# A change to a kernel

A Trainium2 kernel in raw Bass. Each change is traced through the code before it is run; then its result is given, and at the end why.

## The inputs

From the reference program:

~~~python
kernel_name = 'mk_gnn_resnorm_d4_gnn_r32_83a416'
~~~

The reference program's inputs, by name, type and shape:

~~~text
x: float32 [50000, 128]
src: int32 [50000]
dst: int32 [50000]
edge_attr_64: float32 [50000, 64]
edge_type_100: int32 [50000]
L0_gnn_W: float32 [128, 256]
L0_gnn_b: float32 [128]
L1_gnn_W_edge: float32 [192, 128]
L1_gnn_b_edge: float32 [128]
L1_gnn_W_mlp: float32 [256, 128]
L1_gnn_b_mlp: float32 [128]
L2_gnn_basis_weights: float32 [4, 128, 128]
L2_gnn_coefficients: float32 [100, 4]
L2_gnn_loop_weight: float32 [128, 128]
L3_gnn_W: float32 [128, 128]
L3_gnn_att_src: float32 [4, 32]
L3_gnn_att_dst: float32 [4, 32]
L3_gnn_bias: float32 [128]
L3_gnn_bn_gamma: float32 [128]
L3_gnn_bn_beta: float32 [128]
L3_gnn_ln_gamma: float32 [128]
L3_gnn_ln_beta: float32 [128]
L3_gnn_res_W: float32 [128, 128]
L3_gnn_res_b: float32 [128]
L3_gnn_bnres_gamma: float32 [128]
L3_gnn_bnres_beta: float32 [128]
~~~

## The kernel

This version passes the check below. Parts that the changes do not touch are left out, as marked.

~~~python
import concourse.bass as bass
from concourse import mybir
from contextlib import ExitStack
N = 50000
F = 128
P = 128
K = 4
CH = P * K
NCH = -(-N // CH)
NP = NCH * CH
LAST = N - (NCH - 1) * CH
LO = 512
HI = NP // LO
# ... lines 14 to 17 left out
NBASE = 4
EF = 64
SLOTS = 8
# ... lines 21 to 29 left out
def run_chunks(eng, *stages):
    most = max(lag for _, lag in stages)
    head = 1 + -(-most // SLOTS)
    whole = NCH // SLOTS
    def steps(ts):
        for t in ts:
            for work, lag in stages:
                c = t - lag
                if 0 <= c < NCH:
                    work(c, c // SLOTS, c % SLOTS)
    steps(range(head * SLOTS))
    with eng.Fori(head, whole) as i:
        for v in range(SLOTS):
            for work, lag in stages:
                q = i + (v - lag) // SLOTS
                work(i * SLOTS + (v - lag), q, (v - lag) % SLOTS)
    steps(range(whole * SLOTS, NCH + most))
def reused(c, n):
    return not (isinstance(c, int) and c < n)
class Room:
# ... lines 50 to 52 left out
    def sb(self, name, shape, dt=fp32):
        return self.ctx.enter_context(self.nc.sbuf_tensor(f"{self.tag}_{name}", shape, dt))
    def ps(self, name, shape=(P, 512)):
        return self.ctx.enter_context(self.nc.psum_tensor(f"{self.tag}_ps_{name}", list(shape), fp32))
    def sem(self, name):
        self.used.append(self.nc.alloc_semaphore(f"{self.tag}_{name}"))
        return self.used[-1]
# ... lines 60 to 75 left out
def prepare(nc, D, S):
    with ExitStack() as ctx:
# ... lines 78 to 93 left out
        s_store = r.sem("store")
# ... lines 95 to 113 left out
        def _(dve):
# ... lines 115 to 117 left out
            dve.tensor_scalar(gate[:, :], keep[:, :], -1.0, BIG, ALU.add, ALU.mult).then_inc(s_keep, 1)
# ... lines 119 to 129 left out
        def _(pool):
# ... lines 131 to 134 left out
            pool.memset(S["ones"][:, :], 1.0).then_inc(s_id, 1)
            pool.memset(S["eps"][:, :], EPS).then_inc(s_id, 1)
            pool.memset(S["ident"][:, :], 0.0).then_inc(s_id, 1)
            pool.wait_ge(s_id, 5)
            pool.affine_select(out=S["ident"][:, :], in_=S["ident"][:, :], compare_op=ALU.not_equal, fill=1.0,
                               base=0, pattern=[[-1, P]], channel_multiplier=1).then_inc(s_id, 1)
            pool.affine_select(out=S["head"][:, :], in_=S["ones"][:, 0:H], compare_op=ALU.is_ge, fill=0.0,
                               base=0, pattern=[[-HC, H]], channel_multiplier=1).then_inc(s_id, 1)
            pool.affine_select(out=S["head_first"][:, :], in_=S["ones"][:, 0:H], compare_op=ALU.is_equal, fill=0.0,
# ... lines 144 to 147 left out
            pool.affine_select(out=S["before"][:, :], in_=S["ones"][:, 0:P], compare_op=ALU.is_gt, fill=0.0,
                               base=0, pattern=[[1, P]], channel_multiplier=-1).then_inc(s_id, 1)
def edge_sum_rows(nc, D, S):
    with ExitStack() as ctx:
# ... lines 152 to 165 left out
        deg = r.sb("deg", [HI, LO])
        ps_src = [r.ps(f"src{i}") for i in range(2)]
        ps_out = [r.ps(f"out{i}") for i in range(2)]
        ps_count = r.ps("count")
        ps_off = r.ps("off")
# ... lines 171 to 173 left out
        s_store = r.sems("store")
        s_turned = r.sem("turned")
        s_scan = r.sem("scan")
        s_back = r.sem("back")
# ... lines 178 to 182 left out
        s_deg = r.sem("deg")
# ... lines 184 to 186 left out
        def _(sp):
            def load_idx(c, q, u):
# ... lines 189 to 197 left out
            def store(c, q, u):
# ... lines 199 to 201 left out
            run_chunks(sp, (load_idx, 0), (load_keep, 1), (store, 5))
# ... lines 203 to 206 left out
            sp.dma_start(D["deg"].rearrange("(h l) -> h l", l=LO), deg[:, :]).then_inc(s_idx[0], 16)
# ... lines 208 to 217 left out
        def _(pe):
            def turn(c, q, u):
# ... lines 220 to 223 left out
                for k in range(K):
                    ins = pe.transpose(bank[:, k, :], src[:, u, k * F:(k + 1) * F], S["ident"][:, :])
# ... lines 226 to 234 left out
            def back(c, q, u):
                pe.wait_ge(s_scan, c + 1)
                if reused(c, 2):
                    pe.wait_ge(s_out, c - 1)
                cols = run[:, u, :].rearrange("f (p k) -> f k p", k=K)
                for k in range(K):
                    ins = pe.transpose(ps_out[u % 2][:, k * F:(k + 1) * F], cols[:, k, :], S["ident"][:, :])
                ins.then_inc(s_back, 1)
            run_chunks(pe, (turn, 0), (tally, 1), (back, 1))
# ... lines 244 to 246 left out
        def _(dve):
# ... lines 248 to 255 left out
            def scan(c, q, u):
                dve.wait_ge(s_turned, c + 1)
                dve.wait_ge(s_keep[u], 16 * (q + 1))
                if reused(c, SLOTS):
                    dve.wait_ge(s_back, c - SLOTS + 1)
# ... lines 261 to 264 left out
                dve.tensor_tensor_scan(run[:, u, :], keep[:, u, :], ps_src[u % 2][:, :], carry, ALU.mult, ALU.add).then_inc(s_scan, 1)
# ... lines 266 to 269 left out
            dve.tensor_tensor_scan(cum[:, :], S["ones"][0:HI, :], count[:, :], 0.0, ALU.mult, ALU.add).then_inc(s_cnt, 1)
            dve.tensor_scalar(deg[:, :], count[:, :], 1.0, None, ALU.max).then_inc(s_deg, 1)
# ... lines 272 to 275 left out
            dve.tensor_scalar(last[:, :], cum[:, :], before_me[:, 0:1], -1.0 - NP, ALU.add, ALU.add).then_inc(s_cnt, 1)
            dve.wait_ge(s_cnt, 5)
            dve.tensor_tensor(cum[:, :], last[:, :], has[:, :], ALU.mult).then_inc(s_cnt, 1)
            dve.wait_ge(s_cnt, 6)
            dve.tensor_scalar(index[:, :], cum[:, :], float(NP), None, ALU.add).then_inc(s_deg, 1)
        @block.scalar
        def _(act):
            def leave(c, q, u):
                act.wait_ge(s_back, c + 1)
# ... lines 285 to 290 left out
        ins = dve.bn_stats(stats[:, k * 6:(k + 1) * 6], x[:, k * F:(k + 1) * F])
# ... lines 292 to 295 left out
        ins = dve.bn_aggr(mv[:, k, :], stats[:, k * 6:(k + 1) * 6])
    return ins
def row_affine(act, out, x, scale, shift):
    for k in range(K):
        ins = act.activation(out[:, k * F:(k + 1) * F], x[:, k * F:(k + 1) * F], ACT.Identity,
                             bias=shift[:, k:k + 1], scale=scale[:, k:k + 1])
    return ins
def node_mean(nc, D, S):
    with ExitStack() as ctx:
# ... lines 305 to 311 stand in the diff
        mean = r.sb("mean", [P, 2, CH])
        x = r.sb("x", [P, SLOTS, CH])
        xT = r.sb("xT", [P, 2, CH])
        mT = r.sb("mT", [P, 2, CH])
        junk = r.sb("junk", [P, CH])
        ss = r.sb("ss", [P, SLOTS, K])
        nrm = r.sb("nrm", [P, SLOTS, K])
        rn = r.sb("rn", [P, SLOTS, K])
        y = r.sb("y", [P, SLOTS, CH])
        stats = r.sb("stats", [P, SLOTS, K * 6])
        mv = r.sb("mv", [P, SLOTS, K, 2])
        sd = r.sb("sd", [P, SLOTS, K])
# ... lines 324 to 333 stand in the diff
        s_idx = r.sems("idx")
        s_x = r.sems("x")
        s_deg = r.sems("deg")
        s_agg = r.sems("agg")
        s_store = r.sems("store")
        s_rd = r.sem("rd")
        s_mean = r.sem("mean")
# ... lines 341 to 346 stand in the diff
        s_y = r.sem("y")
        s_st = r.sem("st")
        s_mv = r.sem("mv")
        s_sd = r.sem("sd")
# ... lines 351 to 356 left out
        def _(sp):
            def load_idx(c, q, u):
# ... lines 359 to 362 left out
            def load_x(c, q, u):
                if reused(c, SLOTS):
                    sp.wait_ge(s_y, c - SLOTS + 1)
                sp.nop(nofuse=True)
                sp.dma_start(x[:, u, :], rows(D["x0"], c)).then_inc(s_x[u], 16)
                if reused(c, SLOTS):
                    sp.wait_ge(s_rd, c - SLOTS + 1)
                sp.nop(nofuse=True)
                sp.dma_start(deg[:, u, :], vec(D["deg"], c)).then_inc(s_deg[u], 16)
            def store(c, q, u):
# ... lines 373 to 379 stand in the diff
        def _(pool):
            def fetch(c, q, u):
                pool.wait_ge(s_idx[u], 16 * (q + 1))
                if reused(c, SLOTS):
# ... lines 384 to 387 left out
        def _(pe):
            pe.wait_ge(s_w, 32)
            for h in range(2):
                ins = pe.transpose(ps_x[0][:, h * F:(h + 1) * F], w[:, h * F:(h + 1) * F], S["ident"][:, :])
            ins.then_inc(s_wps, 1)
            def turn(c, q, u):
# ... lines 394 to 398 left out
                for k in range(K):
                    pe.transpose(ps_x[u % 2][:, k * P:(k + 1) * P], x[:, u, k * F:(k + 1) * F], S["ident"][:, :])
                pe.wait_ge(s_mean, c + 1)
                for k in range(K):
                    ins = pe.transpose(ps_m[u % 2][:, k * P:(k + 1) * P], mean[:, u % 2, k * F:(k + 1) * F], S["ident"][:, :])
                ins.then_inc(s_turned, 1)
# ... lines 405 to 422 stand in the diff
                act.wait_ge(s_turned, c + 1)
                if reused(c, 2):
                    act.wait_ge(s_mm, c - 1)
# ... lines 426 to 434 stand in the diff
                act.activation(nrm[:, u, :], ss[:, u, :], ACT.Sqrt).then_inc(s_nrm, 1)
            def deviation(c, q, u):
                act.wait_ge(s_mv, c + 1)
                act.activation(sd[:, u, :], mv[:, u, :, 1], ACT.Sqrt, bias=S["eps"][:, 0:1]).then_inc(s_sd, 1)
            def normalise(c, q, u):
                act.wait_ge(s_shift, c + 1)
# ... lines 441 to 454 stand in the diff
            def scale(c, q, u):
                dve.wait_ge(s_rd, c + 1)
                dve.wait_ge(s_agg[u], 16 * K * (q + 1))
                if reused(c, 2):
# ... lines 459 to 465 stand in the diff
                dve.reciprocal(rn[:, u, :], nrm[:, u, :]).then_inc(s_rn, 1)
            def inverse(c, q, u):
                dve.wait_ge(s_sd, c + 1)
                dve.reciprocal(rs[:, u, :], sd[:, u, :]).then_inc(s_rs, 1)
            def residual(c, q, u):
                dve.wait_ge(s_rn, 2 * c + 2)
                if reused(c, SLOTS):
# ... lines 473 to 479 stand in the diff
                dve.scalar_tensor_tensor(shift[:, u, :], mv[:, u, :, 0], -1.0, rs[:, u, :], ALU.mult, ALU.mult).then_inc(s_shift, 1)
            def statistics(c, q, u):
                dve.wait_ge(s_y, c + 1)
                row_stats(dve, y[:, u, :], stats[:, u, :]).then_inc(s_st, 1)
# ... lines 484 to 491 stand in the diff
        wd = r.sb("wd", [P, F])
        we = r.sb("we", [EF, F])
        b = r.sb("b", [P, 1])
# ... lines 495 to 506 left out
        hid = r.sb("hid", [P, 2, CH])
# ... lines 508 to 510 left out
        ps_d = [r.ps(f"d{i}") for i in range(2)]
        ps_f = [r.ps(f"f{i}") for i in range(2)]
        ps_h = [r.ps(f"h{i}") for i in range(2)]
        ps_o = r.ps("o")
        ps_c = r.ps("c")
        s_w = r.sem("w")
# ... lines 517 to 520 left out
        s_store = r.sems("store")
# ... lines 522 to 529 left out
        s_mm = r.sem("mm")
        s_hid = r.sem("hid")
        s_ef = r.sem("ef")
        s_scan = r.sem("scan")
        s_back = r.sem("back")
# ... lines 535 to 538 left out
        def _(sp):
            def load_idx(c, q, u):
# ... lines 541 to 558 left out
            def store(c, q, u):
# ... lines 560 to 566 left out
            run_chunks(sp, (load_idx, 0), (load_rest, 1), (store_coef, 4), (store, 5))
# ... lines 568 to 580 left out
        def _(dve):
# ... lines 582 to 586 left out
            def scan(c, q, u):
                dve.wait_ge(s_hid, c + 1)
                dve.tensor_tensor(ef[:, u % 2, :], dT[:, u, :], hid[:, u % 2, :], ALU.add).then_inc(s_ef, 1)
                dve.wait_ge(s_ef, c + 1)
                dve.wait_ge(s_gate[u], 16 * (q + 1))
                if reused(c, SLOTS):
                    dve.wait_ge(s_back, c - SLOTS + 1)
# ... lines 594 to 597 left out
                dve.tensor_tensor_scan(run[:, u, :], gate[:, u, :], ef[:, u % 2, :], carry, ALU.add, ALU.max).then_inc(s_scan, 1)
# ... lines 599 to 605 left out
        def _(pe):
            pe.wait_ge(s_w, 64)
            def turn(c, q, u):
# ... lines 609 to 613 left out
                for k in range(K):
                    pe.transpose(bank[:, k, :], diff[:, u % 2, k * F:(k + 1) * F], S["ident"][:, :])
                bank = ps_f[u % 2][0:EF, :].rearrange("f (p k) -> f k p", k=K)
                for k in range(K):
                    ins = pe.transpose(bank[:, k, :], feat[:, u, k * EF:(k + 1) * EF], S["ident"][:, :])
                ins.then_inc(s_turned, 1)
            def multiply(c, q, u):
                pe.wait_ge(s_T, c + 1)
                if reused(c, 2):
                    pe.wait_ge(s_hid, c - 1)
                pe.matmul(ps_h[u % 2][:, :], wd[:, :], dT[:, u, :], start=True, stop=False)
                pe.matmul(ps_h[u % 2][:, :], we[:, :], fT[:, u % 2, :], start=False, stop=True).then_inc(s_mm, 1)
            def back(c, q, u):
                pe.wait_ge(s_scan, c + 1)
                if reused(c, 1):
                    pe.wait_ge(s_out, c)
                cols = run[:, u, :].rearrange("f (p k) -> f k p", k=K)
                for k in range(K):
                    ins = pe.transpose(ps_o[:, k * F:(k + 1) * F], cols[:, k, :], S["ident"][:, :])
                ins.then_inc(s_back, 1)
# ... lines 634 to 641 left out
            run_chunks(pe, (turn, 0), (multiply, 1), (back, 2), (coefficients, 2))
        @block.scalar
        def _(act):
            act.dma_start(wd[:, :], D["L1_gnn_W_edge"][0:F, :]).then_inc(s_w, 16)
            act.dma_start(we[:, :], D["L1_gnn_W_edge"][F:F + EF, :]).then_inc(s_w, 16)
            act.dma_start(b[:, :], D["L1_gnn_b_edge"].unsqueeze(1)).then_inc(s_w, 16)
            act.dma_start(coef[:, :], D["L2_gnn_coefficients"]).then_inc(s_w, 16)
            act.wait_ge(s_w, 64)
            def copy(c, q, u):
# ... lines 651 to 653 left out
                if reused(c, 2):
                    act.wait_ge(s_mm, c - 1)
                act.activation(fT[:, u % 2, :], ps_f[u % 2][0:EF, :], ACT.Copy)
                act.activation(dT[:, u, :], ps_d[u % 2][:, :], ACT.Copy).then_inc(s_T, 1)
            def hidden(c, q, u):
                act.wait_ge(s_mm, c + 1)
                if reused(c, 2):
                    act.wait_ge(s_ef, c - 1)
                act.activation(hid[:, u % 2, :], ps_h[u % 2][:, :], ACT.Relu, bias=b[:, 0:1]).then_inc(s_hid, 1)
            def leave(c, q, u):
                act.wait_ge(s_back, c + 1)
                if reused(c, SLOTS):
                    act.wait_ge(s_store[u], 16 * q)
                act.activation(out[:, u, :], ps_o[:, :], ACT.Copy).then_inc(s_out, 1)
# ... lines 668 to 670 left out
                    act.wait_ge(s_coef_store[u], 16 * q)
                act.activation(edge_coef[:, u, :], ps_c[:, 0:K * NBASE], ACT.Copy).then_inc(s_coef_out, 1)
            run_chunks(act, (copy, 0), (hidden, 1), (leave, 2), (leave_coef, 2))
def node_mlp(nc, D, S):
# ... lines 675 to 681 stand in the diff
        xT = r.sb("xT", [P, 2, CH])
        mT = r.sb("mT", [P, 2, CH])
        hid = r.sb("hid", [P, 2, CH])
        y = r.sb("y", [P, SLOTS, CH])
        stats = r.sb("stats", [P, SLOTS, K * 6])
        mv = r.sb("mv", [P, SLOTS, K, 2])
        sd = r.sb("sd", [P, SLOTS, K])
        rs = r.sb("rs", [P, SLOTS, K])
        out = r.sb("out", [P, SLOTS, CH])
# ... lines 691 to 696 stand in the diff
        s_agg = r.sems("agg")
        s_store = r.sems("store")
        s_turned = r.sem("turned")
# ... lines 700 to 705 stand in the diff
        s_sd = r.sem("sd")
        s_rs = r.sem("rs")
        s_out = r.sem("out")
        ctx.callback(r.close)
        block = ctx.enter_context(nc.Block())
        @block.sync
        def _(sp):
            def load_idx(c, q, u):
# ... lines 714 to 717 left out
            def load_x(c, q, u):
                if reused(c, SLOTS):
                    sp.wait_ge(s_y, c - SLOTS + 1)
                sp.nop(nofuse=True)
                sp.dma_start(x[:, u, :], rows(D["x1"], c)).then_inc(s_x[u], 16)
            def store(c, q, u):
# ... lines 724 to 730 stand in the diff
        def _(pool):
            def fetch(c, q, u):
                pool.wait_ge(s_idx[u], 16 * (q + 1))
                if reused(c, SLOTS):
# ... lines 735 to 738 left out
        def _(pe):
            pe.wait_ge(s_w, 48)
            def turn(c, q, u):
# ... lines 742 to 744 left out
                for k in range(K):
                    pe.transpose(ps_x[u % 2][:, k * P:(k + 1) * P], x[:, u, k * F:(k + 1) * F], S["ident"][:, :])
                pe.wait_ge(s_agg[u], 16 * K * (q + 1))
                for k in range(K):
                    ins = pe.transpose(ps_m[u % 2][:, k * P:(k + 1) * P], agg[:, u, k * F:(k + 1) * F], S["ident"][:, :])
                ins.then_inc(s_turned, 1)
            def multiply(c, q, u):
# ... lines 752 to 769 stand in the diff
                    act.wait_ge(s_mm, c - 1)
# ... lines 771 to 790 stand in the diff
            def moments(c, q, u):
                dve.wait_ge(s_st, c + 1)
                row_moments(dve, stats[:, u, :], mv[:, u, :, :]).then_inc(s_mv, 1)
            def inverse(c, q, u):
                dve.wait_ge(s_sd, c + 1)
                dve.reciprocal(rs[:, u, :], sd[:, u, :]).then_inc(s_rs, 1)
            def normalise(c, q, u):
                dve.wait_ge(s_rs, c + 1)
                if reused(c, SLOTS):
                    dve.wait_ge(s_store[u], 16 * q)
                for k in range(K):
# ... lines 802 to 808 stand in the diff
        basis = r.sb("basis", [P, NBASE * F])
        idx = r.sb("idx", [P, SLOTS, K], i32)
        keep = r.sb("keep", [P, SLOTS, CH], bf16)
        coef = r.sb("coef", [P, SLOTS, K * NBASE])
        src = r.sb("src", [P, SLOTS, CH])
        xT = r.sb("xT", [P, 2, CH])
# ... lines 815 to 818 left out
        ps_x = r.ps("x")
        ps_y = [r.ps(f"y{k}") for k in range(K)]
        ps_m = [r.ps(f"m{i}") for i in range(2)]
        ps_o = r.ps("o")
        s_w = r.sem("w")
# ... lines 824 to 827 left out
        s_store = r.sems("store")
        s_turned = r.sem("turned")
        s_T = r.sem("T")
        s_mm = r.sem("mm")
# ... lines 832 to 834 left out
        s_mT = r.sem("mT")
        s_scan = r.sem("scan")
        s_back = r.sem("back")
# ... lines 838 to 841 left out
        def _(sp):
            def load_idx(c, q, u):
# ... lines 844 to 856 left out
            def store(c, q, u):
# ... lines 858 to 860 left out
            run_chunks(sp, (load_idx, 0), (load_rest, 1), (store, 7))
# ... lines 862 to 872 left out
        def _(pe):
            pe.wait_ge(s_w, 16 * NBASE)
            def turn(c, q, u):
# ... lines 876 to 878 left out
                for k in range(K):
                    ins = pe.transpose(ps_x[:, k * P:(k + 1) * P], src[:, u, k * F:(k + 1) * F], S["ident"][:, :])
                ins.then_inc(s_turned, 1)
            def multiply(c, q, u):
                pe.wait_ge(s_T, c + 1)
                for k in range(K):
                    if reused(c, 1):
                        pe.wait_ge(s_msg, K * (c - 1) + k + 1)
                    pe.matmul(ps_y[k][:, :], xT[:, u % 2, k * P:(k + 1) * P], basis[:, :], start=True, stop=True).then_inc(s_mm, 1)
            def turn_message(c, q, u):
# ... lines 889 to 892 left out
                for k in range(K):
                    ins = pe.transpose(bank[:, k, :], msg[:, u % 2, k * F:(k + 1) * F], S["ident"][:, :])
                ins.then_inc(s_mT, 1)
            def back(c, q, u):
                pe.wait_ge(s_scan, c + 1)
                if reused(c, 1):
                    pe.wait_ge(s_out, c)
                cols = run[:, u, :].rearrange("f (p k) -> f k p", k=K)
                for k in range(K):
                    ins = pe.transpose(ps_o[:, k * F:(k + 1) * F], cols[:, k, :], S["ident"][:, :])
                ins.then_inc(s_back, 1)
            run_chunks(pe, (turn, 0), (multiply, 1), (turn_message, 2), (back, 4))
        @block.scalar
        def _(act):
            for b in range(NBASE):
                act.dma_start(basis[:, b * F:(b + 1) * F], D["L2_gnn_basis_weights"][b, :, :]).then_inc(s_w, 16)
            def copy(c, q, u):
                act.wait_ge(s_turned, c + 1)
                if reused(c, 2):
                    act.wait_ge(s_mm, K * (c - 1))
                act.activation(xT[:, u % 2, :], ps_x[:, :], ACT.Copy).then_inc(s_T, 1)
            def first(c, q, u):
                act.wait_ge(s_coef[u], 16 * (q + 1))
                for k in range(K):
                    act.wait_ge(s_mm, K * c + k + 1)
                    if reused(c, 1):
                        act.wait_ge(s_part, 2 * K * (c - 1) + 2 * (k // 2) * 2 + k % 2 + 1)
                    act.activation(part[:, 0, k * F:(k + 1) * F], ps_y[k][:, 0:F], ACT.Copy,
                                   scale=coef[:, u, k * NBASE:k * NBASE + 1]).then_inc(s_first, 1)
            def leave(c, q, u):
                act.wait_ge(s_back, c + 1)
                if reused(c, SLOTS):
                    act.wait_ge(s_store[u], 16 * q)
                act.activation(out[:, u, :], ps_o[:, :], ACT.Copy).then_inc(s_out, 1)
            run_chunks(act, (copy, 0), (first, 1), (leave, 4))
        @block.vector
        def _(dve):
            def combine(c, q, u):
                for pair in range(K // 2):
                    for b in range(1, NBASE):
                        for k in (2 * pair, 2 * pair + 1):
# ... lines 934 to 941 left out
                            ins = dve.scalar_tensor_tensor(into, ps_y[k][:, b * F:(b + 1) * F],
                                                           coef[:, u, k * NBASE + b:k * NBASE + b + 1],
                                                           part[:, b - 1, f], ALU.mult, ALU.add)
                            ins.then_inc(s_msg if b == NBASE - 1 else s_part, 1)
            def scan(c, q, u):
                dve.wait_ge(s_mT, c + 1)
                dve.wait_ge(s_keep[u], 16 * (q + 1))
                if reused(c, SLOTS):
                    dve.wait_ge(s_back, c - SLOTS + 1)
# ... lines 951 to 954 left out
                dve.tensor_tensor_scan(run[:, u, :], keep[:, u, :], ps_m[u % 2][:, :], carry, ALU.mult, ALU.add).then_inc(s_scan, 1)
            run_chunks(dve, (combine, 1), (scan, 3))
def node_relations(nc, D, S):
    with ExitStack() as ctx:
# ... lines 959 to 966 left out
        deg = r.sb("deg", [P, SLOTS, K])
        sdeg = r.sb("sdeg", [P, SLOTS, K])
        rdeg = r.sb("rdeg", [P, SLOTS, K])
        agg = r.sb("agg", [P, SLOTS, CH])
        x = r.sb("x", [P, SLOTS, CH])
        xT = r.sb("xT", [P, 2, CH])
# ... lines 973 to 983 left out
        ps_o = [r.ps(f"o{i}") for i in range(2)]
# ... lines 985 to 987 left out
        s_w = r.sem("w")
# ... lines 989 to 995 left out
        s_deg = r.sems("deg")
        s_agg = r.sems("agg")
        s_store = r.sems("store")
        s_tab_store = r.sems("tab_store")
        s_sdeg = r.sem("sdeg")
        s_rdeg = r.sem("rdeg")
        s_turned = r.sem("turned")
        s_T = r.sem("T")
        s_mm = r.sem("mm")
        s_pre = r.sem("pre")
        s_y = r.sem("y")
# ... lines 1007 to 1021 left out
        def _(sp):
            def load_idx(c, q, u):
# ... lines 1024 to 1027 left out
            def load_x(c, q, u):
                if reused(c, SLOTS):
                    sp.wait_ge(s_y, c - SLOTS + 1)
# ... lines 1031 to 1035 left out
                sp.dma_start(deg[:, u, :], vec(D["deg"], c)).then_inc(s_deg[u], 16)
            def store(c, q, u):
# ... lines 1038 to 1059 left out
        def _(pe):
            pe.wait_ge(s_w, 80)
            pe.transpose(ps_h[0][:, 0:P], w[:, :], S["ident"][:, :]).then_inc(s_wps, 1)
# ... lines 1063 to 1065 left out
            def turn(c, q, u):
# ... lines 1067 to 1072 left out
            def multiply(c, q, u):
# ... lines 1074 to 1079 left out
                ins.then_inc(s_mm, 1)
# ... lines 1081 to 1105 left out
        def _(act):
            act.dma_start(loop[:, :], D["L2_gnn_loop_weight"]).then_inc(s_w, 16)
            act.dma_start(w[:, :], D["L3_gnn_W"]).then_inc(s_w, 16)
            act.dma_start(S["res_w"][:, :], D["L3_gnn_res_W"]).then_inc(s_w, 16)
            act.dma_start(att[:, 0:1], D["L3_gnn_att_src"].rearrange("h c -> (h c)").unsqueeze(1)).then_inc(s_w, 16)
            act.dma_start(att[:, 1:2], D["L3_gnn_att_dst"].rearrange("h c -> (h c)").unsqueeze(1)).then_inc(s_w, 16)
            act.wait_ge(s_wps, 1)
            act.activation(wT[:, :], ps_h[0][:, 0:P], ACT.Copy).then_inc(s_wT, 1)
            act.wait_ge(s_w, 80)
# ... lines 1115 to 1117 left out
            def root(c, q, u):
# ... lines 1119 to 1121 left out
                act.activation(sdeg[:, u, :], deg[:, u, :], ACT.Sqrt).then_inc(s_sdeg, 1)
            def copy(c, q, u):
                act.wait_ge(s_turned, c + 1)
                if reused(c, 2):
                    act.wait_ge(s_mm, c - 1)
                act.activation(xT[:, u % 2, :], ps_x[:, :], ACT.Copy).then_inc(s_T, 1)
            def deviation(c, q, u):
                act.wait_ge(s_mv, c + 1)
                act.activation(sd[:, u, :], mv[:, u, :, 1], ACT.Sqrt, bias=S["eps"][:, 0:1]).then_inc(s_sd, 1)
# ... lines 1131 to 1143 left out
            def normalise(c, q, u):
# ... lines 1145 to 1151 left out
        def _(dve):
            dve.wait_ge(s_w, 80)
            for j in range(2):
                dve.tensor_scalar(heads[:, j * H:(j + 1) * H], S["head"][:, :], att[:, j:j + 1], None, ALU.mult).then_inc(s_heads, 1)
            def invert(c, q, u):
# ... lines 1157 to 1159 left out
                dve.reciprocal(rdeg[:, u, :], sdeg[:, u, :]).then_inc(s_rdeg, 1)
            def residual(c, q, u):
                dve.wait_ge(s_mm, c + 1)
# ... lines 1163 to 1168 left out
            def inverse(c, q, u):
                dve.wait_ge(s_sd, c + 1)
                dve.reciprocal(rs[:, u, :], sd[:, u, :]).then_inc(s_rs, 1)
            def relu_add(c, q, u):
# ... lines 1173 to 1175 left out
                dve.scalar_tensor_tensor(y[:, u, :], pre[:, u % 2, :], 0.0, x[:, u, :], ALU.max, ALU.add).then_inc(s_y, 1)
            def shifts(c, q, u):
                dve.wait_ge(s_rs, c + 1)
                dve.scalar_tensor_tensor(shift[:, u, :], mv[:, u, :, 0], -1.0, rs[:, u, :], ALU.mult, ALU.mult).then_inc(s_shift, 1)
            def row_statistics(c, q, u):
                dve.wait_ge(s_y, c + 1)
                row_stats(dve, y[:, u, :], stats[:, u, :]).then_inc(s_st, 1)
            def moments(c, q, u):
                dve.wait_ge(s_st, c + 1)
                row_moments(dve, stats[:, u, :], mv[:, u, :, :]).then_inc(s_mv, 1)
            def statistics(c, q, u):
# ... lines 1187 to 1194 left out
def edge_attention(nc, D, S):
    with ExitStack() as ctx:
# ... lines 1197 to 1214 left out
        ps_o = [r.ps(f"o{i}") for i in range(2)]
# ... lines 1216 to 1219 left out
        s_store = r.sems("store")
# ... lines 1221 to 1231 left out
        s_back = r.sem("back")
# ... lines 1233 to 1236 left out
        def _(sp):
            def load_idx(c, q, u):
# ... lines 1239 to 1248 left out
            def store(c, q, u):
# ... lines 1250 to 1266 left out
        def _(dve):
            dve.memset(top[:, 0, 0:1], -BIG).then_inc(s_first, 1)
            def logits(c, q, u):
# ... lines 1270 to 1272 left out
                dve.tensor_tensor(lin[:, u % 2, :, :], a_src, a_dst, ALU.add).then_inc(s_lin, 1)
                dve.wait_ge(s_lin, c + 1)
                dve.scalar_tensor_tensor(logit[:, u % 2, :, :], lin[:, u % 2, :, :], 0.2, lin[:, u % 2, :, :], ALU.mult, ALU.max).then_inc(s_logit, 1)
            def maximum(c, q, u):
                dve.wait_ge(s_turned, c + 1)
                dve.wait_ge(s_gate[u], 16 * (q + 1))
                if reused(c, 1):
                    if reused(c, SLOTS):
                        dve.wait_ge(s_back, c - SLOTS + 1)
# ... lines 1282 to 1284 left out
                dve.tensor_tensor_scan(top[:, u, 1:CH + 1], gate[:, u, :], ps_a[u % 2][:, :], top[:, u, 0:1], ALU.add, ALU.max).then_inc(s_top, 1)
# ... lines 1286 to 1288 left out
                dve.tensor_tensor(moved[:, u % 2, :], top[:, u, 0:CH], gate[:, u, :], ALU.add).then_inc(s_moved, 1)
# ... lines 1290 to 1292 left out
            def sums(c, q, u):
                dve.wait_ge(s_exp, c + 1)
                dve.tensor_tensor(wrow[:, u % 2, :], grow[:, u % 2, 1, :], ps_h[u % 2][:, :], ALU.mult).then_inc(s_wrow, 1)
                if reused(c, SLOTS):
                    dve.wait_ge(s_back, c - SLOTS + 1)
# ... lines 1298 to 1302 left out
                dve.tensor_tensor_scan(den[:, u, :], decay[:, u % 2, 1, :], grow[:, u % 2, 1, :], first, ALU.mult, ALU.add).then_inc(s_scan, 1)
                dve.wait_ge(s_wrow, c + 1)
                dve.tensor_tensor_scan(num[:, u, :], decay[:, u % 2, 1, :], wrow[:, u % 2, :], second, ALU.mult, ALU.add).then_inc(s_scan, 1)
            run_chunks(dve, (logits, 0), (maximum, 1), (sums, 2))
        @block.tensor
        def _(pe):
            def turn(c, q, u):
# ... lines 1310 to 1320 left out
            def back(c, q, u):
                pe.wait_ge(s_scan, 2 * (c + 1))
                if reused(c, 2):
                    pe.wait_ge(s_out, c - 1)
                cols = num[:, u, :].rearrange("f (p k) -> f k p", k=K)
                for k in range(K):
                    pe.transpose(ps_o[u % 2][:, k * F:(k + 1) * F], cols[:, k, :], S["ident"][:, :])
                cols = [t.rearrange("f (p k) -> f k p", k=K) for t in (den[:, u, :], top[:, u, 1:CH + 1])]
                for k in range(K):
                    for j in range(2):
                        at = (2 * k + j) * H
                        ins = pe.matmul(ps_d[u % 2][:, at:at + H], cols[j][:, k, :], S["head_first"][:, :], start=True, stop=True)
                ins.then_inc(s_back, 1)
            run_chunks(pe, (turn, 0), (back, 3))
        @block.scalar
        def _(act):
            def widen(c, q, u):
# ... lines 1338 to 1341 left out
                act.activation(wide[:, u % 2, :, :].rearrange("p k (h c) -> p (k h) c", h=H),
                               flat.unsqueeze(2).to_broadcast([P, K * H, HC]), ACT.Copy).then_inc(s_wide, 1)
# ... lines 1344 to 1349 left out
            def leave(c, q, u):
                act.wait_ge(s_back, c + 1)
# ... lines 1352 to 1358 left out
def node_attention(nc, D, S):
    with ExitStack() as ctx:
        r = Room(nc, ctx, "n3")
        bias = r.sb("bias", [P, 1])
# ... lines 1363 to 1371 left out
        s_bias = r.sem("bias")
# ... lines 1373 to 1375 left out
        s_store = r.sems("store")
# ... lines 1377 to 1382 left out
        s_mm = r.sem("mm")
# ... lines 1384 to 1388 left out
        def _(sp):
            def load_idx(c, q, u):
# ... lines 1391 to 1399 left out
            def store(c, q, u):
# ... lines 1401 to 1415 left out
        def _(dve):
# ... lines 1417 to 1420 left out
            def exponents(c, q, u):
# ... lines 1422 to 1424 left out
                dve.tensor_tensor(four("lin", v), cut(own, u, F, F + H), cut(own, u, F + H, W3), ALU.add).then_inc(s_step, 1)
                dve.wait_ge(s_step, 3 * c + 1)
                dve.scalar_tensor_tensor(four("logit", v), four("lin", v), 0.2, four("lin", v), ALU.mult, ALU.max).then_inc(s_step, 1)
# ... lines 1428 to 1433 left out
            def weigh(c, q, u):
# ... lines 1435 to 1437 left out
                dve.tensor_tensor(four("den", v), cut(agg, u, F, F + H), pair[:, 0, :, :], ALU.mult).then_inc(s_fold, 1)
                dve.wait_ge(s_fold, 3 * c + 1)
                dve.tensor_tensor(four("den", v), four("den", v), pair[:, 1, :, :], ALU.add).then_inc(s_fold, 1)
                dve.wait_ge(s_fold, 3 * c + 2)
                dve.reciprocal(four("rden", v), four("den", v)).then_inc(s_fold, 1)
# ... lines 1443 to 1448 left out
                if reused(c, 2):
                    dve.wait_ge(s_mm, c - 1)
# ... lines 1451 to 1455 left out
            def statistics(c, q, u):
# ... lines 1457 to 1463 left out
        def _(act):
            act.dma_start(bias[:, :], D["L3_gnn_bias"].unsqueeze(1)).then_inc(s_bias, 16)
# ... lines 1466 to 1469 left out
            def leave(c, q, u):
                act.wait_ge(s_mm, c + 1)
# ... lines 1472 to 1474 left out
                act.activation(out[:, u, :], ps_t[u % 2][:, :], ACT.Identity, bias=bias[:, 0:1]).then_inc(s_out, 1)
# ... lines 1476 to 1478 left out
        def _(pe):
            def add(c, q, u):
# ... lines 1481 to 1487 left out
                ins.then_inc(s_mm, 1)
            run_chunks(pe, (add, 1))
def finish(nc, D, S):
    with ExitStack() as ctx:
# ... lines 1492 to 1512 left out
        xT = r.sb("xT", [P, 2, CH])
# ... lines 1514 to 1533 left out
        s_store = r.sems("store")
# ... lines 1535 to 1545 left out
        s_mm = r.sem("mm")
        s_sum = r.sem("sum")
        s_relu = r.sem("relu")
        s_y = r.sem("y")
# ... lines 1550 to 1554 left out
        def _(sp):
            for j, name in enumerate(("bn_gamma", "bn_beta", "ln_gamma", "ln_beta", "res_b", "bnres_gamma", "bnres_beta")):
                sp.dma_start(cols[:, j:j + 1], D[f"L3_gnn_{name}"].unsqueeze(1)).then_inc(s_cols, 16)
# ... lines 1558 to 1562 left out
            def load_x(c, q, u):
# ... lines 1564 to 1567 left out
            def store(c, q, u):
# ... lines 1569 to 1576 left out
        def _(pool):
# ... lines 1578 to 1583 left out
            def residual(c, q, u):
# ... lines 1585 to 1622 left out
                dve.tensor_scalar(diag[:, j, :], S["ident"][:, :], vecs[:, 2 + j:3 + j], None, ALU.mult).then_inc(s_diag, 1)
# ... lines 1624 to 1670 left out
        def _(act):
            act.wait_ge(s_aggr, 1)
            act.activation(dev[:, :], mvs[:, :, 1], ACT.Sqrt, bias=S["eps"][:, 0:1]).then_inc(s_dev, 1)
            def deviation(i):
# ... lines 1675 to 1684 left out
            def copy(c, q, u):
# ... lines 1686 to 1689 left out
            def normalise(c, q, u):
# ... lines 1691 to 1701 left out
        def _(pe):
# ... lines 1703 to 1717 left out
            def turn(c, q, u):
# ... lines 1719 to 1724 left out
            def multiply(c, q, u):
# ... lines 1726 to 1742 left out
        S = {"iota": r.sb("iota", [P, LO], fp16), "iota_p": r.sb("iota_p", [P, 1]), "ones": r.sb("ones", [P, LO]),
             "eps": r.sb("eps", [P, 1]), "ident": r.sb("ident", [P, P]), "before": r.sb("before", [P, P]),
             "hi": r.sb("hi", [P, NP // P]), "lo": r.sb("lo", [P, NP // P]),
             "head": r.sb("head", [P, H]), "head_first": r.sb("head_first", [P, H]),
             "res_w": r.sb("res_w", [P, F]),
             "res_stats": r.sb("res_stats", [P, 6 * NCH]), "gat_stats": r.sb("gat_stats", [P, 6 * NCH])}
# ... lines 1749 to 1778 left out
    D = {n: nc.dram_tensor(f"in_{n}", a.shape, mybir.dt.from_np(a.dtype), kind="ExternalInput").ap()
         for n, a in arrays.items()}
    D["x4"] = nc.dram_tensor("out_x4", (NP, F), fp32, kind="ExternalOutput").ap()
    for name, shape, dt in SCRATCH:
        D[name] = nc.dram_tensor(f"tmp_{name}", shape, dt, kind="Internal").ap()
# ... lines 1784 to 1786 left out
~~~

## The check

Each version is built for the chip and then run in the instruction-level simulator with its race detector on. The run must end, and the outputs must be finite and agree with the reference within bounds. A version can fail by a data race, a semaphore race, a deadlock, NaN or inf, wrong values, a read of memory that it has not written, or a refusal by the build. The simulator fills memory that was never written with NaN and refuses most reads of bytes that still belong to an earlier tile.

## Change 1, to the kernel above

~~~diff
--- before.py
+++ after.py
@@ -305,7 +305,8 @@
         r = Room(nc, ctx, "n0")
         w = r.sb("w", [P, 2 * F])
         wt = r.sb("wt", [P, 2 * F])
-        b = r.sb("b", [1, F])
+        b = r.sb("b", [P, 1])
+        hid = r.sb("hid", [P, 2, CH])
         idx = r.sb("idx", [P, SLOTS, K], i32)
         deg = r.sb("deg", [P, SLOTS, K])
         agg = r.sb("agg", [P, SLOTS, CH])
@@ -324,10 +325,11 @@
         rs = r.sb("rs", [P, SLOTS, K])
         shift = r.sb("shift", [P, SLOTS, K])
         out = r.sb("out", [P, SLOTS, CH])
-        ps_rdeg = r.ps("rdeg")
+        rdeg = r.sb("rdeg", [P, SLOTS * K])
         ps_x = [r.ps(f"x{i}") for i in range(2)]
         ps_m = [r.ps(f"m{i}") for i in range(2)]
         ps_o = [r.ps(f"o{i}") for i in range(2)]
+        ps_b = [r.ps(f"b{i}") for i in range(2)]
         s_w = r.sem("w")
         s_wps = r.sem("wps")
         s_wt = r.sem("wt")
@@ -341,6 +343,8 @@
         s_turned = r.sem("turned")
         s_T = r.sem("T")
         s_mm = r.sem("mm")
+        s_hid = r.sem("hid")
+        s_back = r.sem("back")
         s_sq = r.sem("sq")
         s_nrm = r.sem("nrm")
         s_rn = r.sem("rn")
@@ -373,7 +377,7 @@
                 sp.wait_ge(s_out, c + 1)
                 sp.nop(nofuse=True)
                 sp.dma_start(rows(D["x1"], c), out[:, u, :]).then_inc(s_store[u], 16)
-            run_chunks(sp, (load_idx, 0), (load_x, 0), (store, 9))
+            run_chunks(sp, (load_idx, 0), (load_x, 0), (store, 10))
             for u in range(SLOTS):
                 sp.wait_ge(s_store[u], 16 * len(range(u, NCH, SLOTS)))
         @block.gpsimd
@@ -405,18 +409,21 @@
             def multiply(c, q, u):
                 pe.wait_ge(s_T, c + 1)
                 if reused(c, 2):
+                    pe.wait_ge(s_hid, c - 1)
+                pe.matmul(ps_o[u % 2][:, :], wt[:, 0:F], xT[:, u % 2, :], start=True, stop=False)
+                pe.matmul(ps_o[u % 2][:, :], wt[:, F:2 * F], mT[:, u % 2, :], start=False, stop=True).then_inc(s_mm, 1)
+            def back(c, q, u):
+                pe.wait_ge(s_hid, c + 1)
+                if reused(c, 2):
                     pe.wait_ge(s_y, c - 1)
                 for k in range(K):
-                    o = ps_o[u % 2][:, k * F:(k + 1) * F]
-                    pe.matmul(o, xT[:, u % 2, k * P:(k + 1) * P], wt[:, 0:F], start=True, stop=False)
-                    pe.matmul(o, mT[:, u % 2, k * P:(k + 1) * P], wt[:, F:2 * F], start=False, stop=False)
-                    ins = pe.matmul(o, S["ones"][0:1, 0:P], b[0:1, :], start=False, stop=True)
-                ins.then_inc(s_mm, 1)
-            run_chunks(pe, (turn, 0), (multiply, 1))
+                    ins = pe.transpose(ps_b[u % 2][:, k * F:(k + 1) * F], hid[:, u % 2, k * P:(k + 1) * P], S["ident"][:, :])
+                ins.then_inc(s_back, 1)
+            run_chunks(pe, (turn, 0), (back, 2), (multiply, 1))
         @block.scalar
         def _(act):
             act.dma_start(w[:, :], D["L0_gnn_W"]).then_inc(s_w, 16)
-            act.dma_start(b[:, :], D["L0_gnn_b"].unsqueeze(0)).then_inc(s_w, 16)
+            act.dma_start(b[:, :], D["L0_gnn_b"].unsqueeze(1)).then_inc(s_w, 16)
             act.wait_ge(s_wps, 1)
             act.activation(wt[:, :], ps_x[0][:, 0:2 * F], ACT.Copy).then_inc(s_wt, 1)
             def copy(c, q, u):
@@ -426,9 +433,9 @@
                 act.activation(xT[:, u % 2, :], ps_x[u % 2][:, :], ACT.Copy)
                 act.activation(mT[:, u % 2, :], ps_m[u % 2][:, :], ACT.Copy).then_inc(s_T, 1)
             def squares(c, q, u):
-                act.wait_ge(s_mm, c + 1)
-                for k in range(K):
-                    ins = act.activation(junk[:, k * F:(k + 1) * F], ps_o[u % 2][:, k * F:(k + 1) * F], ACT.Square,
+                act.wait_ge(s_back, c + 1)
+                for k in range(K):
+                    ins = act.activation(junk[:, k * F:(k + 1) * F], ps_b[u % 2][:, k * F:(k + 1) * F], ACT.Square,
                                          accum_out=ss[:, u, k:k + 1])
                 ins.then_inc(s_sq, 1)
                 act.wait_ge(s_sq, c + 1)
@@ -441,14 +448,21 @@
                 if reused(c, SLOTS):
                     act.wait_ge(s_store[u], 16 * q)
                 row_affine(act, out[:, u, :], y[:, u, :], rs[:, u, :], shift[:, u, :]).then_inc(s_out, 1)
-            run_chunks(act, (deviation, 4), (copy, 0), (squares, 1), (normalise, 5))
+            run_chunks(act, (deviation, 5), (copy, 0), (squares, 2), (normalise, 6))
         @block.vector
         def _(dve):
             def invert(c, q, u):
                 dve.wait_ge(s_deg[u], 16 * (q + 1))
                 if reused(c, SLOTS):
                     dve.wait_ge(s_mean, c - SLOTS + 1)
-                dve.reciprocal(ps_rdeg[:, u * K:(u + 1) * K], deg[:, u, :]).then_inc(s_rd, 1)
+                dve.reciprocal(rdeg[:, u * K:(u + 1) * K], deg[:, u, :]).then_inc(s_rd, 1)
+            def shifted(c, q, u):
+                if not reused(c, 1):
+                    dve.wait_ge(s_w, 32)
+                dve.wait_ge(s_mm, c + 1)
+                if reused(c, 2):
+                    dve.wait_ge(s_back, c - 1)
+                dve.tensor_scalar(hid[:, u % 2, :], ps_o[u % 2][:, :], b[:, 0:1], None, ALU.add).then_inc(s_hid, 1)
             def clamp(c, q, u):
                 dve.wait_ge(s_nrm, c + 1)
                 dve.tensor_scalar(nrm[:, u, :], nrm[:, u, :], 1e-12, None, ALU.max).then_inc(s_rn, 1)
@@ -459,7 +473,7 @@
                     dve.wait_ge(s_turned, c - 1)
                 dve.tensor_tensor(mean[:, u % 2, :].rearrange("p (k f) -> p k f", k=K),
                                   agg[:, u, :].rearrange("p (k f) -> p k f", k=K),
-                                  ps_rdeg[:, u * K:(u + 1) * K].unsqueeze(2).to_broadcast([P, K, F]),
+                                  rdeg[:, u * K:(u + 1) * K].unsqueeze(2).to_broadcast([P, K, F]),
                                   ALU.mult).then_inc(s_mean, 1)
             def norm_inverse(c, q, u):
                 dve.wait_ge(s_rn, 2 * c + 1)
@@ -473,7 +487,7 @@
                     dve.wait_ge(s_out, c - SLOTS + 1)
                 for k in range(K):
                     f = slice(k * F, (k + 1) * F)
-                    ins = dve.scalar_tensor_tensor(y[:, u, f], ps_o[u % 2][:, f], rn[:, u, k:k + 1], x[:, u, f], ALU.mult, ALU.add)
+                    ins = dve.scalar_tensor_tensor(y[:, u, f], ps_b[u % 2][:, f], rn[:, u, k:k + 1], x[:, u, f], ALU.mult, ALU.add)
                 ins.then_inc(s_y, 1)
             def shifts(c, q, u):
                 dve.wait_ge(s_rs, c + 1)
@@ -484,8 +498,8 @@
             def moments(c, q, u):
                 dve.wait_ge(s_st, c + 1)
                 row_moments(dve, stats[:, u, :], mv[:, u, :, :]).then_inc(s_mv, 1)
-            run_chunks(dve, (invert, 0), (inverse, 5), (scale, 0), (shifts, 5), (clamp, 2), (statistics, 3),
-                       (norm_inverse, 2), (moments, 3), (residual, 2))
+            run_chunks(dve, (invert, 0), (shifted, 1), (inverse, 6), (scale, 0), (shifts, 6), (clamp, 3), (statistics, 4),
+                       (norm_inverse, 3), (moments, 4), (residual, 3))
 def edge_max(nc, D, S):
     with ExitStack() as ctx:
         r = Room(nc, ctx, "e1")
@@ -675,7 +689,7 @@
     with ExitStack() as ctx:
         r = Room(nc, ctx, "n1")
         w = r.sb("w", [P, 2 * F])
-        b = r.sb("b", [1, F])
+        b = r.sb("b", [P, 1])
         idx = r.sb("idx", [P, SLOTS, K], i32)
         agg = r.sb("agg", [P, SLOTS, CH])
         x = r.sb("x", [P, SLOTS, CH])
@@ -691,6 +705,7 @@
         ps_x = [r.ps(f"x{i}") for i in range(2)]
         ps_m = [r.ps(f"m{i}") for i in range(2)]
         ps_o = [r.ps(f"o{i}") for i in range(2)]
+        ps_b = [r.ps(f"b{i}") for i in range(2)]
         s_w = r.sem("w")
         s_idx = r.sems("idx")
         s_x = r.sems("x")
@@ -700,6 +715,7 @@
         s_T = r.sem("T")
         s_mm = r.sem("mm")
         s_hid = r.sem("hid")
+        s_back = r.sem("back")
         s_y = r.sem("y")
         s_st = r.sem("st")
         s_mv = r.sem("mv")
@@ -724,7 +740,7 @@
                 sp.wait_ge(s_out, c + 1)
                 sp.nop(nofuse=True)
                 sp.dma_start(rows(D["x2"], c), out[:, u, :]).then_inc(s_store[u], 16)
-            run_chunks(sp, (load_idx, 0), (load_x, 0), (store, 7))
+            run_chunks(sp, (load_idx, 0), (load_x, 0), (store, 8))
             for u in range(SLOTS):
                 sp.wait_ge(s_store[u], 16 * len(range(u, NCH, SLOTS)))
         @block.gpsimd
@@ -752,18 +768,21 @@
                 pe.wait_ge(s_T, c + 1)
                 if reused(c, 2):
                     pe.wait_ge(s_hid, c - 1)
-                for k in range(K):
-                    o = ps_o[u % 2][:, k * F:(k + 1) * F]
-                    pe.matmul(o, xT[:, u % 2, k * P:(k + 1) * P], w[:, 0:F], start=True, stop=False)
-                    pe.matmul(o, mT[:, u % 2, k * P:(k + 1) * P], w[:, F:2 * F], start=False, stop=False)
-                    ins = pe.matmul(o, S["ones"][0:1, 0:P], b[0:1, :], start=False, stop=True)
-                ins.then_inc(s_mm, 1)
-            run_chunks(pe, (turn, 0), (multiply, 1))
+                pe.matmul(ps_o[u % 2][:, :], w[:, 0:F], xT[:, u % 2, :], start=True, stop=False)
+                pe.matmul(ps_o[u % 2][:, :], w[:, F:2 * F], mT[:, u % 2, :], start=False, stop=True).then_inc(s_mm, 1)
+            def back(c, q, u):
+                pe.wait_ge(s_hid, c + 1)
+                if reused(c, 2):
+                    pe.wait_ge(s_y, c - 1)
+                for k in range(K):
+                    ins = pe.transpose(ps_b[u % 2][:, k * F:(k + 1) * F], hid[:, u % 2, k * P:(k + 1) * P], S["ident"][:, :])
+                ins.then_inc(s_back, 1)
+            run_chunks(pe, (turn, 0), (back, 2), (multiply, 1))
         @block.scalar
         def _(act):
             for h in range(2):
                 act.dma_start(w[:, h * F:(h + 1) * F], D["L1_gnn_W_mlp"][h * F:(h + 1) * F, :]).then_inc(s_w, 16)
-            act.dma_start(b[:, :], D["L1_gnn_b_mlp"].unsqueeze(0)).then_inc(s_w, 16)
+            act.dma_start(b[:, :], D["L1_gnn_b_mlp"].unsqueeze(1)).then_inc(s_w, 16)
             def copy(c, q, u):
                 act.wait_ge(s_turned, c + 1)
                 if reused(c, 2):
@@ -771,20 +790,22 @@
                 act.activation(xT[:, u % 2, :], ps_x[u % 2][:, :], ACT.Copy)
                 act.activation(mT[:, u % 2, :], ps_m[u % 2][:, :], ACT.Copy).then_inc(s_T, 1)
             def hidden(c, q, u):
+                if not reused(c, 1):
+                    act.wait_ge(s_w, 48)
                 act.wait_ge(s_mm, c + 1)
                 if reused(c, 2):
-                    act.wait_ge(s_y, c - 1)
-                act.activation(hid[:, u % 2, :], ps_o[u % 2][:, :], ACT.Relu).then_inc(s_hid, 1)
+                    act.wait_ge(s_back, c - 1)
+                act.activation(hid[:, u % 2, :], ps_o[u % 2][:, :], ACT.Relu, bias=b[:, 0:1]).then_inc(s_hid, 1)
             def deviation(c, q, u):
                 act.wait_ge(s_mv, c + 1)
                 act.activation(sd[:, u, :], mv[:, u, :, 1], ACT.Sqrt, bias=S["eps"][:, 0:1]).then_inc(s_sd, 1)
-            run_chunks(act, (deviation, 3), (copy, 0), (hidden, 1))
+            run_chunks(act, (deviation, 4), (copy, 0), (hidden, 1))
         @block.vector
         def _(dve):
             def residual(c, q, u):
-                dve.wait_ge(s_hid, c + 1)
+                dve.wait_ge(s_back, c + 1)
                 dve.wait_ge(s_x[u], 16 * (q + 1))
-                dve.scalar_tensor_tensor(y[:, u, :], x[:, u, :], 2.0, hid[:, u % 2, :], ALU.mult, ALU.add).then_inc(s_y, 1)
+                dve.scalar_tensor_tensor(y[:, u, :], x[:, u, :], 2.0, ps_b[u % 2][:, :], ALU.mult, ALU.add).then_inc(s_y, 1)
             def statistics(c, q, u):
                 dve.wait_ge(s_y, c + 1)
                 row_stats(dve, y[:, u, :], stats[:, u, :]).then_inc(s_st, 1)
@@ -802,7 +823,7 @@
                     f = slice(k * F, (k + 1) * F)
                     ins = dve.tensor_scalar(out[:, u, f], y[:, u, f], mv[:, u, k, 0:1], rs[:, u, k:k + 1], ALU.subtract, ALU.mult)
                 ins.then_inc(s_out, 1)
-            run_chunks(dve, (residual, 2), (inverse, 3), (statistics, 2), (normalise, 3), (moments, 2))
+            run_chunks(dve, (residual, 3), (inverse, 4), (statistics, 3), (normalise, 4), (moments, 3))
 def edge_relations(nc, D, S):
     with ExitStack() as ctx:
         r = Room(nc, ctx, "e2")
~~~

### Trace

1. The diff, hunk by hunk.
- n0 buffers: `b` goes from [1,F] to [P,1]. `hid` [P,2,CH] and `rdeg` [P,SLOTS*K] are new in SBUF. `ps_rdeg` goes and `ps_b` (2) comes.
- n0 semaphores: `s_hid`, `s_back`.
- n0 sync: store lag 9 to 10.
- n0 PE: `multiply` becomes two matmuls of 512 columns with the weight stationary and waits on `s_hid`. New `back` transposes `hid` into `ps_b`. Order `(turn, 0), (back, 2), (multiply, 1)`.
- n0 scalar: `b` is loaded as a column; `squares` reads `ps_b` after `s_back`; lags 5, 0, 2, 6.
- n0 vector: `invert` writes `rdeg`; new `shifted`; `scale` reads `rdeg`; `residual` reads `ps_b`; new order and lags.
- n1: the same shape, with the bias in the Relu of `hidden`, a new `back`, `ps_b`, `s_back`, and all later lags one higher.

2. Space and operands in n0. PSUM tensors are x, m, o and b, two each, [P,512] fp32, which is 2048 bytes, one bank each: 8 of 8. Before it was 1+2+2+2 = 7. This fits exactly. SBUF gains `hid` at 2*512*4 = 4096 bytes per partition and `rdeg` at 128 bytes, which is small. `shifted` has one PSUM tensor input, a [P,1] scalar and an SBUF output. The Trainium skill allows VectorE one tensor input from PSUM, and a pointer scalar does not count towards that. This is legal.

3. Are the values right? Formerly `xT` slices were stationary and `wt[:, 0:F]` moving, giving [nodes, fout]. Now `wt[:, 0:F]` is [fin, fout] stationary and `xT[:, u % 2, :]` is [fin, 512] moving, giving [fout, 512] with nodes in blocks of P. The bias is then per partition, as `b[:, 0:1]` supplies it. `back` turns block k into columns k*F of `ps_b`, so the old layout returns. The accumulation is start=True/stop=False, then start=False/stop=True, one group per bank. The arithmetic agrees.

4. Buffer reuse in n0.
- `ps_o`: `multiply(c)` waits `s_hid >= c-1`, so `shifted(c-2)` has read the bank.
- `hid`: `shifted(c)` waits `s_back >= c-1`, so `back(c-2)` has read it.
- `ps_b`: `back(c)` waits `s_y >= c-1`, so `residual(c-2)` is done. That residual waited `s_rn >= 2c+2` for its own c, which comes through `clamp` and `s_nrm` from `squares`, so ScalarE has left the bank as well.
- `rdeg`: `scale` waits `s_rd >= c+1`, and `invert` waits `s_mean` before reuse.
- `b`: `shifted(0)` waits `s_w >= 32`, both DMAs in full.
No unordered access is seen here.

5. Does the order of stages progress? `run_chunks` emits, for each t, every stage's `work(t - lag)` in listed order, and each engine issues in program order, a blocked wait holding what follows. With most = 6 on vector, head = 1 + 1 = 2, so t = 0..15 is plain unrolled code. On PE most = 2 and head is also 2. The first trips can therefore be written out.

6. Vector, t = 0: `invert(0)`, `scale(0)`. `shifted(-1)` is skipped by `0 <= c`. `invert(0)` needs the degree DMA. `scale(0)` needs `s_rd >= 1` and `s_agg[0]`; it then brings `s_mean` to 1.
PE, t = 0: weight transposes, then `turn(0)`, which passes `pe.wait_ge(s_mean, c + 1)` at 1 and brings `s_turned` to 1. `back(-2)` and `multiply(-1)` do not exist. Scalar runs `copy(0)` and brings `s_T` to 1. All of trip 0 can finish.

7. Vector, t = 1, in listed order `(invert, 0), (shifted, 1), (inverse, 6), (scale, 0)`: `invert(1)`, then `shifted(0)`, then `scale(1)`. `shifted(0)` executes `dve.wait_ge(s_mm, c + 1)`, that is `s_mm >= 1`. The only increment of `s_mm` in this stage is on the second matmul of `multiply`, so it must come from `multiply(0)`.

8. Where is `multiply(0)` on PE? Its lag is 1, so it stands in t = 1, after `turn(1)`; `back(-1)` is skipped. `turn(1)` contains, in printed lines, `pe.wait_ge(s_mean, c + 1)`, that is `s_mean >= 2`, before its transposes of `mean`. `s_mean` stands at 1 after `scale(0)`; the second increment is `scale(1)`.

9. Can `scale(1)` run? It is behind `shifted(0)` in the vector queue of t = 1. The cycle is: `shifted(0)` waits for `multiply(0)`; `multiply(0)` is queued behind `turn(1)`; `turn(1)` waits for `scale(1)`; `scale(1)` is queued behind `shifted(0)`. Does any engine reorder out of it? The Trainium skill states that VectorE is strict FIFO, and that TensorE pulls only LDWEIGHTS ahead while matmuls start in program order. A semaphore wait ahead of them is not skipped either. Could another increment meet either wait? `s_mean` rises only in `scale`, and `s_mm` only in `multiply`, among the printed lines. The left-out lines of `turn` come before the printed wait and could only add conditions. The cycle closes on every schedule.

10. Did the old order avoid it? Formerly the vector t = 1 list held no wait on `s_mm`: `inverse` and the others had larger lags and `scale(1)` came ahead of `clamp(-1)`. `squares(0)` on scalar took the `s_mm` wait, behind `copy(1)`, and no stage of `turn(1)` depended on scalar's `squares(0)`. The new vector stage ahead of `scale` is what ties the knot.

11. n1 for comparison. PE t: `turn(t)` waits on DMAs, not on vector work of the same trip. `back(t-2)` needs `hidden(t-2)` from scalar t-1 and `residual(t-4)` from vector t-1. Scalar t: `deviation(t-4)` needs `moments(t-4)` from vector t-1; `copy(t)` follows `turn(t)`; `hidden(t-1)` follows `multiply(t-1)`. Vector t: `residual(t-3)` needs `back(t-3)` from PE t-1. No cycle. `hidden(0)` waits `s_w >= 48` before reading `b`; `back` waits `s_y` before refilling `ps_b`. PSUM is again x, m, o, b: 8 banks.

12. Weighing. Space, operands, arithmetic and reuse all hold in the printed lines. The n0 cycle is certain, and is met at chunk 1 of `node_mean`, in the unrolled prologue, before any output of that stage is stored. The forecast is a deadlock between the vector and PE queues.

Verdict before the run: it deadlocks (chance of passing: 2 in 100).

### Result

The version deadlocked.

~~~text
DeadlockException: Deadlock detected!
simulate(): machine quiescent with 24 timeline(s) still parked — deadlock:
  Core 0: PE waits for DVE, DVE waits for PE.
  The program has branches, so an instruction said to be still to come may never run.
  Core 0: PE is stuck at I-2777 (Matmult, kernel.py:407): n0_mean (Sem144) is 1 and must be >= 2. DVE I-3881 (TensorTensor, kernel.py:474) would add 1, but comes 2 instruc
~~~

## Trying a fix

Steps 7 to 9 found it. PE's Matmult at `kernel.py:407` is `turn(1)`: `n0_mean` stands at 1, needs 2. DVE's pending TensorTensor, I-3881, is `scale(1)`, queued behind `shifted(0)`. The message is cut after "2 instruc". Listing `scale` before `shifted` breaks the cycle.

~~~diff
--- before.py
+++ after.py
@@ -499,5 +499,5 @@
                 dve.wait_ge(s_st, c + 1)
                 row_moments(dve, stats[:, u, :], mv[:, u, :, :]).then_inc(s_mv, 1)
-            run_chunks(dve, (invert, 0), (shifted, 1), (inverse, 6), (scale, 0), (shifts, 6), (clamp, 3), (statistics, 4),
+            run_chunks(dve, (invert, 0), (inverse, 6), (scale, 0), (shifted, 1), (shifts, 6), (clamp, 3), (statistics, 4),
                        (norm_inverse, 3), (moments, 4), (residual, 3))
 def edge_max(nc, D, S):
~~~

In trip t, `scale(t)` now frees `turn(t)`, so `multiply(t-1)` can release `shifted(t-1)`. `back(t-2)` needs only `shifted(t-2)` and `residual(t-4)`, both from the previous vector trip; `clamp(t-3)` needs `squares(t-3)` from the previous scalar trip. No buffer or count changes. The remaining risk is a fault in later chunks or in `node_mlp` that the deadlock hid; the printed waits show none. Chance of passing: 90 in 100.

The patched version passed the check.

The run confirms the reorder: the build and the simulator's check pass, `node_mlp` included; the patched version was not run on a chip. The patch cures the fault and keeps the whole change. The claim that `scale(t)` frees `turn(t)` rests partly on the left-out lines of `turn`; the pass bears it out in the simulator. Listing `(multiply, 1)` ahead of `(turn, 0)` on PE would also break the cycle by the printed lines, but was not run.

## Why change 1 failed

The rule comes from program order: a stage that waits for another engine's increment must stand behind everything in its own queue that the other engine needs, directly or through a third engine, to reach that increment. Before the change no vector stage waited on `s_mm`; `clamp` and `residual` stood behind `scale` in the list, and ran a trip later than the `multiply` and `squares` of their chunk. A chip would hang too (not run): the Trainium skill makes VectorE strict FIFO and keeps matmuls in program order.

The trace in hindsight. The trace's forecast was right. Steps 7 to 9 decided it.

Step 6, "All of trip 0 can finish", rested partly on left-out lines of `turn`; the run bears out what mattered there, that `scale(0)` finished and PE went on to `turn(1)`. Steps 2 to 4 and 11, on space, arithmetic, reuse and n1, gain support in the simulator from the patched version, which differs from the failing one only in the vector order of n0.

To carry over. When a stage is inserted or moved in an engine's per-trip list, check whether its wait needs another engine's work that is itself queued behind a wait for something this engine issues later, in the same trip or a later one, directly or through a third engine. Write out the first trip in which the lagged stage exists, and the first in which its reuse waits apply, on every engine of the chain.
